# Reordered start-up and ramp: first loads, ramp matmuls, output stores and second-group preparation

A Trainium2 kernel in raw Bass, reviewed for correctness before it was run.

## The reference

~~~python
import numpy as np
import jax
import jax.numpy as jnp
def _softmax(x, axis=-1):
    return jax.nn.softmax(x, axis=axis)
def _gelu(x):
    return jax.nn.gelu(x, approximate=True)
def _silu(x):
    return jax.nn.silu(x)
def _sigmoid(x):
    return jax.nn.sigmoid(x)
def _layernorm(x, axis=-1, eps=1e-05):
    m = jnp.mean(x, axis=axis, keepdims=True)
    v = jnp.var(x, axis=axis, keepdims=True)
    return (x - m) / jnp.sqrt(v + eps)
def _scatter_add(tgt, idx, src, axis=0):
    return tgt.at[idx].add(src)
def _segment_sum(src, seg, n):
    return jax.ops.segment_sum(src, seg, n)
kernel_name = 'mk_cond_resid_d2_seqx_r2_6278c0'
def setup_inputs(seed: int=0):
    np.random.seed(seed)
    _w = jnp.asarray
    def _rec_inputs():
        import jax
        import jax.numpy as jnp
        _rk = jax.random.key(seed)
        x = -7.109e-05 + 0.9999 * jax.random.normal(jax.random.fold_in(_rk, 1), (32, 128, 2048), jnp.float32)
        _lenS = 128 - jax.random.randint(jax.random.fold_in(_rk, 7), (32,), 0, max(1, 128 // 4) + 1, jnp.int32)
        _lenS2 = 128 - jax.random.randint(jax.random.fold_in(_rk, 8), (32,), 0, max(1, 128 // 4) + 1, jnp.int32)
        itok_B_0_15 = jax.random.randint(jax.random.fold_in(_rk, 11), (32,), 0, 16, jnp.int32)
        itok_B_3_7 = jax.random.randint(jax.random.fold_in(_rk, 12), (32,), 3, 8, jnp.int32)
        return (x, itok_B_0_15, itok_B_3_7)
    x, itok_B_0_15, itok_B_3_7 = _rec_inputs()
    def _L0_cond_setup():
        import jax, jax.numpy as jnp
        import numpy as np
        B, C, T = (64, 128, 2048)
        S, D = (16, 128)
        key = jax.random.key(seed)
        k1, k2, k3 = jax.random.split(key, 3)
        x = jax.random.normal(k1, (B, C, T), dtype=jnp.float32)
        condition = jax.random.randint(k2, (B,), 0, S, dtype=jnp.int64)
        bound = float(np.sqrt(6.0 / C))
        weights = jax.random.uniform(k3, (S, C, D), dtype=jnp.float32, minval=-bound, maxval=bound)
        return {'x': x, 'condition': condition, 'weights': weights}
    _L0_cond_all = _L0_cond_setup()
    _L0_cond_in = {k: v for k, v in _L0_cond_all.items() if k in ('weights',)}
    del _L0_cond_all
    def _L1_cond_setup():
        import jax, jax.numpy as jnp
        import numpy as np
        MAX_LORAS, OUT, IN = (8, 2048, 2048)
        B, S = (4, 1024)
        key = jax.random.key(seed)
        k1, k2, k3 = jax.random.split(key, 3)
        x = jax.random.normal(k1, (B, S, IN), dtype=jnp.float32)
        weight = jax.random.normal(k2, (MAX_LORAS, OUT, IN), dtype=jnp.float32) * 0.02
        adapter_ids = jax.random.randint(k3, (B,), 0, MAX_LORAS, dtype=jnp.int32)
        return {'x': x, 'weight': weight, 'adapter_ids': adapter_ids}
    _L1_cond_all = _L1_cond_setup()
    _L1_cond_in = {k: v for k, v in _L1_cond_all.items() if k in ('weight',)}
    del _L1_cond_all
    return {'x': x, 'itok_B_0_15': itok_B_0_15, 'itok_B_3_7': itok_B_3_7, 'L0_cond_weights': _L0_cond_in['weights'], 'L1_cond_weight': _L1_cond_in['weight']}
def reference(x, itok_B_0_15, itok_B_3_7, L0_cond_weights, L1_cond_weight):
    import jax
    import jax.numpy as jnp
    def _L0_cond_ref(x, condition, weights):
        import jax, jax.numpy as jnp
        import numpy as np
        B, C, T = (64, 128, 2048)
        S, D = (16, 128)
        W = weights[condition]
        return jnp.einsum('bct,bcd->bdt', x, W)
    def _L1_cond_ref(x, weight, adapter_ids):
        import jax, jax.numpy as jnp
        import numpy as np
        MAX_LORAS, OUT, IN = (8, 2048, 2048)
        B, S = (4, 1024)
        w = weight[adapter_ids]
        return jnp.einsum('bsi,boi->bso', x, w)
    x = x + _L0_cond_ref(x, itok_B_0_15, L0_cond_weights)
    x = x + _L1_cond_ref(x, L1_cond_weight, itok_B_3_7)
    return x
_drawn_inputs = setup_inputs
def setup_inputs(seed=0):
    import zlib
    import numpy as np
    out = dict(_drawn_inputs(seed))
    spreads = {}
    factors = {}
    for name, (base, spread) in spreads.items():
        noise = np.random.default_rng([zlib.crc32(name.encode()), seed]).standard_normal(out[name].shape)
        drawn = base * np.exp(spread * noise) if base else spread * noise
        out[name] = jnp.asarray(drawn.astype(out[name].dtype))
    for name, factor in factors.items():
        out[name] = (out[name] * factor).astype(out[name].dtype)
    return out
~~~

## The kernel before

This version passed the check below.

~~~python
from contextlib import ExitStack
import concourse.bass as bass
from concourse import mybir
F32 = mybir.dt.float32
F32R = mybir.dt.float32r
I32 = mybir.dt.int32
ALU = mybir.AluOpType
COPY = mybir.ActivationFunctionType.Copy
AX_X = mybir.AxisListType.X
ds = bass.ds
P = 128
B = 32
T = 2048
NC = 512
CHUNKS = T // NC
STEPS = CHUNKS * B
KB = T // P
SQ = 32
QUAD = P // SQ
PIECES = 4
KP = KB // PIECES
PF = SQ * KP
XF = T // QUAD
OA = NC // SQ
WBUF = KB * NC
HALF = KP * NC // 2
RAMP = 4
AHEAD = 2
UP, DOWN = (0, 1), (2, 3)
XQ = T // PIECES
EXPERTS = 8
MAXQ = 32
DMA = 16
def build(nc, x, cond, adapter, w0, w1, out):
    ctx = ExitStack()
    with ctx:
        def sb(name, shape, dt=F32):
            return ctx.enter_context(nc.sbuf_tensor(name, shape, dt))
        def ps(name, shape):
            return ctx.enter_context(nc.psum_tensor(name, shape, F32))
        def sem(name):
            return ctx.enter_context(nc.semaphore(name))
        w_high = sb("w_high", [P, 2 * WBUF], F32R)
        w_low = sb("w_low", [P, 2 * WBUF], F32R)
        w_nat = [sb(f"w_nat{s}", [P, OA * PF]) for s in range(2)]
        w_turn = [sb(f"w_turn{s}", [P, KP * NC]) for s in range(2)]
        x_nat = sb("x_nat", [P, QUAD * XF])
        x_turn = sb("x_turn", [P, KB * P])
        x_high = [sb(f"x_high{s}", [P, KB * P], F32R) for s in range(2)]
        x_low = [sb(f"x_low{s}", [P, KB * P], F32R) for s in range(2)]
        z_raw = sb("z_raw", [P, NC])
        z_high = sb("z_high", [P, NC], F32R)
        z_low = sb("z_low", [P, NC], F32R)
        a_full = [sb(f"a_full{s}", [P, P]) for s in range(2)]
        a_high = sb("a_high", [P, P], F32R)
        a_low = sb("a_low", [P, P], F32R)
        out_sb = [sb(f"out_sb{s}", [P, NC]) for s in range(2)]
        ident = sb("ident", [P, P])
        chunk_seq, counting, key_row, not_before, at_step, own, before, before_group, hot = (
            x_turn[:, i * P:(i + 1) * P] for i in range(9))
        by_group = hot[:, 0:2 * MAXQ]
        grid = x_turn[:, 9 * P:9 * P + EXPERTS * B].rearrange("p (e b) -> p e b", b=B)
        has = x_turn[:, 11 * P:11 * P + EXPERTS * B].rearrange("p (e b) -> p e b", b=B)
        small = x_turn[:, 13 * P:15 * P]
        counts, score, expert_no = (small[:, i * EXPERTS:(i + 1) * EXPERTS] for i in range(3))
        from_last, other, place, in_first, order = (small[:, 32 + i * B:32 + (i + 1) * B] for i in range(5))
        lead = small[0:1, 32 + 5 * B:32 + 5 * B + 8]
        part_i = sb("part_i", [P, 1], I32)
        seq_i = sb("seq_i", [P, 1], I32)
        quad_i = sb("quad_i", [P, 1], I32)
        ids_row = sb("ids_row", [P, B], I32)
        cond_i = sb("cond_i", [P, 1], I32)
        expert_i = sb("expert_i", [P, 1], I32)
        best_i = sb("best_i", [P, 1], I32)
        first_e = sb("first_e", [P, 1], I32)
        cols = sb("cols", [P, 16])
        COLS = ["seq", "cond", "result", "group", "first_row", "first_eye", "one",
                "quad", "key", "group_key", "rank", "start", "first", "row", "next_group", "expert"]
        def col(first, last=None):
            return cols[:, COLS.index(first):COLS.index(last or first) + 1]
        SEQ, COND, RESULT, GROUP = range(4)
        step_tab = sb("step_tab", [4, STEPS + 2], I32)
        buffer_tab = sb("buffer_tab", [4, STEPS + 2], I32)
        ROW, EYE, FIRST = range(3)
        group_tab = sb("group_tab", [3, 2 * MAXQ + 2], I32)
        first_row_tab = sb("first_row_tab", [1, 1], I32)
        first_seq_tab = sb("first_seq_tab", [1, 8], I32)
        z_ps = [ps(f"z_ps{s}", [P, NC]) for s in range(RAMP)]
        out_ps = ps("out_ps", [P, NC])
        group_ps, group_tab_ps, step_ps = z_ps[1][:, 0:1], z_ps[1][0:3, P:P + 2 * MAXQ], z_ps[0][0:4, 0:STEPS]
        ids_loaded = sem("ids_loaded")
        own_loaded = sem("own_loaded")
        consts_made = sem("consts_made")
        sort_step = sem("sort_step")
        sort_mm = sem("sort_mm")
        first_known = sem("first_known")
        tables_made = sem("tables_made")
        w_loaded = [sem(f"w_loaded{s}") for s in range(2)]
        w_diag = sem("w_diag")
        w_half_turned = sem("w_half_turned")
        w_turned = sem("w_turned")
        w_rounded = sem("w_rounded")
        w_ready = sem("w_ready")
        xq_loaded = [sem(f"xq_loaded{s}") for s in range(RAMP)]
        xq_turned = sem("xq_turned")
        xq_high_made = sem("xq_high_made")
        xq_split = sem("xq_split")
        x_loaded = sem("x_loaded")
        x_turned = sem("x_turned")
        x_high_made = sem("x_high_made")
        x_split = sem("x_split")
        a_loaded = [sem(f"a_loaded{s}") for s in range(2)]
        a_ready = sem("a_ready")
        a_high_made = sem("a_high_made")
        a_split = sem("a_split")
        gemm_done = sem("gemm_done")
        z_copied = sem("z_copied")
        z_split = sem("z_split")
        out_made = sem("out_made")
        out_copied = sem("out_copied")
        out_stored = [sem(f"out_stored{s}") for s in range(2)]
        ramp_high = [x_high[0][:], x_high[1][:]] + [w_high[:, WBUF + s * T:WBUF + (s + 1) * T] for s in (2, 3)]
        ramp_low = [x_low[0][:], x_low[1][:]] + [w_low[:, WBUF + s * T:WBUF + (s + 1) * T] for s in (2, 3)]
        block = ctx.enter_context(nc.Block())
        def by_step(eng, row, t, most, tab=step_tab):
            return eng.value_load(tab[row:row + 1, ds(t, 1)], min_val=0, max_val=most)
        def of_group(eng, row, q, most, least=0):
            return eng.value_load(group_tab[row:row + 1, ds(q, 1)], min_val=least, max_val=most)
        def count_groups(eng):
            return by_step(eng, GROUP, STEPS - 1, MAXQ - 1) + 1
        def load_sequence(eng, b):
            for j in range(QUAD):
                eng.dma_start(x_nat[j * SQ:(j + 1) * SQ, :].rearrange("p (a f) -> p a f", a=QUAD),
                              x[ds(b, 1), :, j * XF:(j + 1) * XF].rearrange("o (a p) f -> p (o a) f", p=SQ))\
                    .then_inc(x_loaded, DMA)
        rows = w1.rearrange("e o i -> (e o) i")
        def first_row(eng):
            return eng.value_load(first_row_tab[:], min_val=0, max_val=rows.shape[0] - NC)
        def first_seq(eng, s):
            return eng.value_load(first_seq_tab[:, s:s + 1], min_val=0, max_val=B - 1)
        def load_piece(eng, m, row, quads):
            chunk = rows[ds(row, NC), :].rearrange("(a p) i -> p a i", p=SQ)
            for j in quads:
                i0 = j * XF + m * PF
                eng.dma_start(w_nat[m % 2][j * SQ:(j + 1) * SQ, :].rearrange("p (a f) -> p a f", f=PF),
                              chunk[:, :, i0:i0 + PF]).then_inc(w_loaded[m % 2], DMA)
        def load_x_quarter(eng, m, s, b, quads):
            for j in quads:
                i0 = j * XF + m * PF
                eng.dma_start(x_nat[j * SQ:(j + 1) * SQ, s * XQ:(s + 1) * XQ].rearrange("p (a f) -> p a f", a=QUAD),
                              x[ds(b, 1), :, i0:i0 + PF].rearrange("o (a p) f -> p (o a) f", p=SQ))\
                    .then_inc(xq_loaded[s], DMA)
        @block.sync
        def _(sp):
            sp.dma_start(ids_row[:], adapter.partition_broadcast(P)).then_inc(ids_loaded, DMA)
            sp.dma_start(cond_i[:], bass.AP(cond.tensor, 0, [[0, CHUNKS], [1, B], [1, 1]])).then_inc(own_loaded, DMA)
            sp.dma_start(expert_i[:], bass.AP(adapter.tensor, 0, [[0, CHUNKS], [1, B], [1, 1]])).then_inc(own_loaded, DMA)
            sp.wait_ge(first_known, 1)
            row0 = first_row(sp)
            load_piece(sp, 0, row0, UP)
            sp.wait_ge(first_known, 2)
            seqs = {}
            for s in (0, 2):
                seqs[s] = first_seq(sp, s)
                load_x_quarter(sp, 0, s, seqs[s], UP + DOWN)
            for m in range(1, PIECES):
                sp.wait_ge(w_turned, m + 1)
                load_piece(sp, m, row0, UP + DOWN)
                for s in (0, 2):
                    sp.wait_ge(xq_turned, (m - 1) * RAMP + s + 1)
                    load_x_quarter(sp, m, s, seqs[s], UP + DOWN)
            sp.wait_ge(tables_made, 2)
            row1 = of_group(sp, ROW, 1, rows.shape[0] - NC)
            for i in range(AHEAD):
                b = by_step(sp, SEQ, RAMP + i, B - 1)
                for m in range(PIECES):
                    if i == 0:
                        sp.wait_ge(xq_turned, (PIECES - 1) * RAMP + m + 1)
                    else:
                        sp.wait_ge(x_turned, 2 * (RAMP + i - 1) + m // 2 + 1)
                    load_x_quarter(sp, m, m, b, UP + DOWN)
                sp.wait_ge(w_turned, PIECES + i + 1)
                load_piece(sp, i, row1, UP + DOWN)
            for m in range(AHEAD, PIECES):
                sp.wait_ge(w_turned, PIECES + m + 1)
                load_piece(sp, m, row1, UP + DOWN)
            with sp.Fori(2, count_groups(sp)) as q:
                row = of_group(sp, ROW, q, rows.shape[0] - NC)
                for m in range(PIECES):
                    sp.wait_ge(w_turned, q * PIECES + m + 1)
                    load_piece(sp, m, row, UP + DOWN)
        @block.gpsimd
        def _(pool):
            pool.sem_inc(x_split, 2 * RAMP)
            nc.gpsimd.iota(grid, [[1, EXPERTS], [0, B]], channel_multiplier=0,
                           allow_small_or_imprecise_dtypes=True).then_inc(consts_made, 1)
            nc.gpsimd.iota(expert_no, [[1, EXPERTS]], channel_multiplier=0,
                           allow_small_or_imprecise_dtypes=True).then_inc(consts_made, 1)
            nc.gpsimd.iota(from_last, [[-1, B]], base=B, channel_multiplier=0,
                           allow_small_or_imprecise_dtypes=True).then_inc(consts_made, 1)
            nc.gpsimd.memset(ident[:], 0.0).then_inc(consts_made, 1)
            nc.gpsimd.iota(chunk_seq.rearrange("p (c b) -> p c b", b=B), [[512, CHUNKS], [1, B]], channel_multiplier=0,
                           allow_small_or_imprecise_dtypes=True).then_inc(consts_made, 1)
            nc.gpsimd.iota(counting, [[1, P]], channel_multiplier=0,
                           allow_small_or_imprecise_dtypes=True).then_inc(consts_made, 1)
            nc.gpsimd.iota(part_i[:], [[0, 1]], channel_multiplier=1).then_inc(consts_made, 1)
            pool.wait_ge(consts_made, 4)
            nc.gpsimd.affine_select(out=ident[:], in_=ident[:], compare_op=ALU.not_equal, fill=1.0, base=0,
                                    pattern=[[-1, P]], channel_multiplier=1).then_inc(consts_made, 1)
            pool.wait_ge(consts_made, CONSTS)
            def x_rest(t, s, halves=(0, 1)):
                for h in halves:
                    half = slice(h * T // 2, (h + 1) * T // 2)
                    pool.wait_ge(x_high_made, t * 2 + (h + 1))
                    nc.gpsimd.tensor_tensor(x_low[s][:, half], x_turn[:, half], x_high[s][:, half], ALU.subtract)\
                        .then_inc(x_split, 1)
            def z_rest(t):
                pool.wait_ge(z_copied, 2 * t + 2)
                nc.gpsimd.tensor_tensor(z_low[:], z_raw[:], z_high[:], ALU.subtract).then_inc(z_split, 1)
            def add_eye(s, loads):
                pool.wait_ge(a_loaded[s], loads * DMA)
                nc.gpsimd.tensor_tensor(a_full[s][:], a_full[s][:], ident[:], ALU.add).then_inc(a_ready, 1)
            def a_rest(t, s):
                pool.wait_ge(a_high_made, t + 1)
                nc.gpsimd.tensor_tensor(a_low[:], a_full[s][:], a_high[:], ALU.subtract).then_inc(a_split, 1)
            for m in range(PIECES):
                for s in range(RAMP):
                    part = slice(m * XQ, (m + 1) * XQ)
                    pool.wait_ge(xq_high_made, m * RAMP + s + 1)
                    nc.gpsimd.tensor_tensor(ramp_low[s][:, part], x_turn[:, s * XQ:(s + 1) * XQ], ramp_high[s][:, part],
                                            ALU.subtract).then_inc(xq_split, 1)
                if m == 0:
                    add_eye(0, 1)
                if m == 1:
                    a_rest(0, 0)
                    add_eye(1, 1)
            z_rest(0)
            x_rest(4, 0, (0,))
            a_rest(1, 1)
            z_rest(1)
            x_rest(4, 0, (1,))
            add_eye(0, 2)
            a_rest(2, 0)
            z_rest(2)
            add_eye(1, 2)
            a_rest(3, 1)
            z_rest(3)
            x_rest(5, 1)
            add_eye(0, 3)
            a_rest(4, 0)
            with pool.Fori(RAMP // 2, STEPS // 2 - 1) as p:
                for s in (1, 0):
                    t = 2 * p + (2 - s)
                    z_rest(t - 1)
                    x_rest(t + 1, 1 - s)
                    add_eye(s, p + (2 - s))
                    a_rest(t, s)
            z_rest(STEPS - 2)
            add_eye(1, STEPS // 2)
            a_rest(STEPS - 1, 1)
        @block.scalar
        def _(act):
            act.sem_inc(out_copied, 1)
            act.sem_inc(x_loaded, (RAMP + AHEAD) * QUAD * DMA)
            act.sem_inc(x_high_made, 2 * RAMP)
            def load_x(t):
                load_sequence(act, by_step(act, SEQ, t, B - 1))
            def load_a(t, s):
                c = by_step(act, COND, t, w0.shape[0] - 1)
                act.dma_start(a_full[s][:], w0[ds(c, 1), :, :].rearrange("o c d -> (o c) d"))\
                    .then_inc(a_loaded[s], DMA)
            def take_x(t, s):
                for h in range(2):
                    half = slice(h * T // 2, (h + 1) * T // 2)
                    act.wait_ge(x_turned, t * 2 + (h + 1))
                    nc.scalar.activation(x_high[s][:, half], x_turn[:, half], COPY).then_inc(x_high_made, 1)
            def take_z(t, s, raw=True):
                act.wait_ge(gemm_done, t + 2)
                if raw:
                    nc.scalar.activation(z_raw[:], z_ps[s][:], COPY).then_inc(z_copied, 1)
                nc.scalar.activation(z_high[:], z_ps[s][:], COPY).then_inc(z_copied, 1)
            def take_out(t, s, stored):
                at = by_step(act, RESULT, t, B * P * T - NC)
                if stored is not None:
                    act.wait_ge(out_stored[s], stored * DMA)
                act.wait_ge(out_made, t + 1)
                nc.scalar.activation(out_sb[s][:], out_ps[:], COPY).then_inc(out_copied, 1)
                act.wait_ge(out_copied, t + 2)
                act.dma_start(bass.AP(out.tensor, at, [[T, P], [1, NC]]), out_sb[s][:]).then_inc(out_stored[s], DMA)
            def take_a(t, s):
                act.wait_ge(a_ready, t + 1)
                nc.scalar.activation(a_high[:], a_full[s][:], COPY).then_inc(a_high_made, 1)
            def beside(t, s, stored, more=True):
                take_z(t - 1, 1 - s)
                if more:
                    take_x(t + 1, 1 - s)
                    load_x(t + 2)
                    act.wait_ge(a_split, t)
                    load_a(t + 1, 1 - s)
                take_out(t - 1, 1 - s, stored)
                take_a(t, s)
            act.wait_ge(consts_made, CONSTS)
            nc.scalar.activation(out_sb[0][:, 0:1], ident[:, 0:1], COPY)
            act.wait_ge(first_known, 1)
            load_piece(act, 0, first_row(act), DOWN)
            act.wait_ge(first_known, 2)
            seqs = {}
            for s in (1, 3):
                seqs[s] = first_seq(act, s)
                load_x_quarter(act, 0, s, seqs[s], DOWN + UP)
            def round_w(m, h):
                if h == 0:
                    act.wait_ge(w_half_turned, m + 1)
                else:
                    act.wait_ge(w_turned, m + 3)
                at = m * KP * NC + h * HALF
                nc.scalar.activation(w_high[:, at:at + HALF], w_turn[m % 2][:, h * HALF:(h + 1) * HALF], COPY)\
                    .then_inc(w_rounded, 1)
            def round_x_quarter(m, s):
                act.wait_ge(xq_turned, m * RAMP + s + 1)
                nc.scalar.activation(ramp_high[s][:, m * XQ:(m + 1) * XQ], x_turn[:, s * XQ:(s + 1) * XQ], COPY)\
                    .then_inc(xq_high_made, 1)
            for m in range(PIECES):
                round_w(m, 0)
                round_x_quarter(m, 0)
                round_w(m, 1)
                for s in range(1, RAMP):
                    round_x_quarter(m, s)
                    if s in seqs and m < PIECES - 1:
                        load_x_quarter(act, m + 1, s, seqs[s], DOWN + UP)
                if m == 0:
                    act.wait_ge(tables_made, 2)
                    load_a(0, 0)
                    load_a(1, 1)
                if m == 1:
                    take_a(0, 0)
                if m == 2:
                    act.wait_ge(a_split, 1)
                    load_a(2, 0)
            take_z(0, 0)
            take_x(4, 0)
            take_out(0, 0, None)
            take_a(1, 1)
            act.wait_ge(out_made, 1)
            take_z(1, 1)
            act.wait_ge(a_split, 2)
            load_a(3, 1)
            take_out(1, 1, None)
            take_a(2, 0)
            act.wait_ge(out_made, 2)
            take_z(2, 2)
            take_x(5, 1)
            load_x(6)
            act.wait_ge(a_split, 3)
            load_a(4, 0)
            take_out(2, 0, 1)
            take_a(3, 1)
            act.wait_ge(out_made, 3)
            take_z(3, 3)
            act.wait_ge(a_split, 4)
            load_a(5, 1)
            take_out(3, 1, 1)
            take_a(4, 0)
            with act.Fori(RAMP // 2, STEPS // 2 - 1) as p:
                beside(2 * p + 1, 1, p)
                beside(2 * p + 2, 0, p)
            beside(STEPS - 1, 1, STEPS // 2 - 1, more=False)
            take_z(STEPS - 1, 1, raw=False)
            take_out(STEPS - 1, 1, STEPS // 2 - 1)
            for s in range(2):
                act.wait_ge(out_stored[s], STEPS // 2 * DMA)
        @block.vector
        def _(dve):
            done = [0]
            def link(instruction):
                done[0] += 1
                instruction.then_inc(sort_step, 1)
                dve.wait_ge(sort_step, done[0])
            dve.sem_inc(w_turned, 2)
            dve.sem_inc(x_turned, 2 * RAMP)
            nc.vector.memset(cols[:], 0.0).then_inc(sort_step, 1)
            nc.vector.memset(step_tab[:], 0).then_inc(sort_step, 1)
            done[0] = 2
            dve.wait_ge(consts_made, CONSTS)
            nc.vector.tensor_scalar(seq_i[:], part_i[:], B - 1, None, ALU.bitwise_and).then_inc(sort_step, 1)
            nc.vector.tensor_scalar(quad_i[:], part_i[:], P - B, None, ALU.bitwise_and).then_inc(sort_step, 1)
            done[0] += 2
            dve.wait_ge(sort_step, done[0])
            nc.vector.tensor_copy(col("seq"), seq_i[:]).then_inc(sort_step, 1)
            nc.vector.tensor_copy(col("quad"), quad_i[:]).then_inc(sort_step, 1)
            nc.vector.tensor_scalar(col("result"), quad_i[:], float(NC // B), None, ALU.mult).then_inc(sort_step, 1)
            nc.vector.memset(col("one"), 1.0).then_inc(sort_step, 1)
            done[0] += 4
            dve.wait_ge(sort_step, done[0])
            link(nc.vector.scalar_tensor_tensor(out=col("result"), in0=col("seq"), scalar=float(P * T),
                                                in1=col("result"), op0=ALU.mult, op1=ALU.add))
            dve.wait_ge(ids_loaded, DMA)
            link(nc.vector.tensor_tensor(has, ids_row[:].unsqueeze(1).to_broadcast([P, EXPERTS, B]), grid, ALU.is_equal))
            link(nc.vector.tensor_reduce(counts, has, AX_X, ALU.add))
            link(nc.vector.scalar_tensor_tensor(out=score, in0=counts, scalar=float(EXPERTS), in1=expert_no,
                                                op0=ALU.mult, op1=ALU.add))
            link(nc.vector.tensor_reduce(best_i[:], score, AX_X, ALU.max))
            link(nc.vector.tensor_scalar(first_e[:], best_i[:], EXPERTS - 1, None, ALU.bitwise_and))
            nc.vector.tensor_scalar(first_row_tab[:], first_e[0:1, :], T.bit_length() - 1, None, ALU.logical_shift_left)\
                .then_inc(first_known, 1)
            link(nc.vector.tensor_tensor(in_first, ids_row[:], first_e[:].to_broadcast([P, B]), ALU.is_equal))
            link(nc.vector.tensor_tensor(order, in_first, from_last, ALU.mult))
            link(nc.vector.max(lead, order[0:1, :]))
            nc.vector.tensor_scalar(first_seq_tab[:], lead, -1.0, float(B), ALU.mult, ALU.add).then_inc(first_known, 1)
            link(nc.vector.tensor_tensor(other, ids_row[:], first_e[:].to_broadcast([P, B]), ALU.not_equal))
            link(nc.vector.scalar_tensor_tensor(out=place, in0=ids_row[:], scalar=1.0, in1=other,
                                                op0=ALU.add, op1=ALU.mult))
            link(nc.vector.scalar_tensor_tensor(
                out=key_row.rearrange("p (c b) -> p c b", b=B),
                in0=place.unsqueeze(1).to_broadcast([P, CHUNKS, B]), scalar=float(B),
                in1=chunk_seq.rearrange("p (c b) -> p c b", b=B), op0=ALU.mult, op1=ALU.add))
            link(nc.vector.tensor_tensor(own, key_row, ident[:], ALU.mult))
            link(nc.vector.reduce_sum(col("key"), own, AX_X))
            nc.vector.tensor_scalar(before, key_row, col("key"), None, ALU.is_lt).then_inc(sort_step, 1)
            nc.vector.tensor_tensor(col("group_key"), col("key"), col("seq"), ALU.subtract).then_inc(sort_step, 1)
            nc.vector.tensor_scalar(not_before, key_row, col("key"), None, ALU.is_ge).then_inc(sort_step, 1)
            done[0] += 3
            dve.wait_ge(sort_step, done[0])
            nc.vector.tensor_scalar(before_group, key_row, col("group_key"), None, ALU.is_lt).then_inc(sort_step, 1)
            nc.vector.reduce_sum(col("rank"), before, AX_X).then_inc(sort_step, 1)
            done[0] += 2
            dve.wait_ge(sort_step, done[0])
            link(nc.vector.reduce_sum(col("start"), before_group, AX_X))
            link(nc.vector.tensor_tensor(col("first"), col("rank"), col("start"), ALU.is_equal))
            assert done[0] == RANKED
            nc.vector.tensor_scalar(at_step, counting, col("rank"), None, ALU.is_equal).then_inc(sort_step, 1)
            dve.wait_ge(own_loaded, 2 * DMA)
            nc.vector.tensor_copy(col("cond"), cond_i[:]).then_inc(sort_step, 1)
            nc.vector.tensor_copy(col("expert"), expert_i[:]).then_inc(sort_step, 1)
            nc.vector.tensor_scalar(col("row"), col("quad"), float(NC // B), None, ALU.mult).then_inc(sort_step, 1)
            nc.vector.tensor_tensor(col("first_eye"), col("quad"), col("first"), ALU.mult).then_inc(sort_step, 1)
            done[0] += 5
            dve.wait_ge(sort_step, done[0])
            link(nc.vector.scalar_tensor_tensor(out=col("row"), in0=col("expert"), scalar=float(T),
                                                in1=col("row"), op0=ALU.mult, op1=ALU.add))
            nc.vector.tensor_tensor(col("first_row"), col("row"), col("first"), ALU.mult).then_inc(sort_step, 1)
            dve.wait_ge(sort_mm, 1)
            nc.vector.tensor_scalar(col("group"), group_ps, -1.0, None, ALU.add).then_inc(sort_step, 1)
            nc.vector.tensor_copy(col("next_group"), group_ps).then_inc(sort_step, 1)
            done[0] += 3
            dve.wait_ge(sort_step, done[0])
            nc.vector.tensor_scalar(by_group[:, 0:MAXQ], counting[:, 0:MAXQ], col("group"), None,
                                    ALU.is_equal).then_inc(sort_step, 1)
            nc.vector.tensor_scalar(by_group[:, MAXQ:], counting[:, 0:MAXQ], col("next_group"), None,
                                    ALU.is_ge).then_inc(sort_step, 1)
            done[0] += 2
            assert done[0] == GROUPED
            dve.wait_ge(sort_mm, 2)
            nc.vector.tensor_copy(group_tab[:, 0:2 * MAXQ], group_tab_ps).then_inc(tables_made, 1)
            dve.wait_ge(sort_mm, 3)
            link(nc.vector.tensor_copy(step_tab[:, 0:STEPS], step_ps))
            nc.vector.tensor_scalar(buffer_tab[:], step_tab[:], 1, WBUF.bit_length() - 1, ALU.bitwise_and,
                                    ALU.logical_shift_left).then_inc(tables_made, 1)
            def add_identity(n, m, eye):
                squares = bass.AP(w_nat[m % 2], m * KP * PF, [[OA * PF, P], [PF + SQ, KP], [1, SQ]])
                one = ident[:, ds(eye, SQ)].unsqueeze(1).to_broadcast([P, KP, SQ])
                nc.vector.tensor_tensor(squares, squares, one, ALU.add).then_inc(w_diag, 1)
                dve.wait_ge(w_diag, n + 1)
            def turn(m, r0, r1):
                nat = w_nat[m % 2][:].rearrange("p (a r c) -> p r a c", r=KP, c=SQ)
                turned = w_turn[m % 2][:].rearrange("p (r a c) -> p r a c", r=KP, c=SQ)
                return nc.vector.transpose(turned[:, r0:r1], nat[:, r0:r1])
            def turn_x_by_quarters(i):
                for m in range(PIECES):
                    dve.wait_ge(xq_loaded[m], (PIECES + i + 1) * (QUAD * DMA))
                    if i == 0:
                        dve.wait_ge(xq_split, (PIECES - 1) * RAMP + m + 1)
                    else:
                        dve.wait_ge(x_split, 2 * (RAMP + i - 1) + m // 2 + 1)
                    part = slice(m * XQ, (m + 1) * XQ)
                    turned = nc.vector.transpose(x_turn[:, part].rearrange("p (k a c) -> p k a c", a=QUAD, c=SQ),
                                                 x_nat[:, part].rearrange("p (a k c) -> p k a c", a=QUAD, c=SQ))
                    if m % 2 == 1:
                        turned.then_inc(x_turned, 1)
            def turn_x(t, ahead):
                dve.wait_ge(x_loaded, t * (QUAD * DMA) + (ahead + 1) * (QUAD * DMA))
                for h in range(2):
                    blocks = slice(h * KB // 2, (h + 1) * KB // 2)
                    dve.wait_ge(x_split, t * 2 + (2 * ahead - 1 + h))
                    nc.vector.transpose(x_turn[:].rearrange("p (k a c) -> p k a c", a=QUAD, c=SQ)[:, blocks],
                                        x_nat[:].rearrange("p (a k c) -> p k a c", a=QUAD, c=SQ)[:, blocks])\
                        .then_inc(x_turned, 1)
            def turn_x_quarter(m, s):
                dve.wait_ge(xq_loaded[s], (m + 1) * (QUAD * DMA))
                if m > 0:
                    dve.wait_ge(xq_split, (m - 1) * RAMP + s + 1)
                part = slice(s * XQ, (s + 1) * XQ)
                nc.vector.transpose(x_turn[:, part].rearrange("p (k a c) -> p k a c", a=QUAD, c=SQ),
                                    x_nat[:, part].rearrange("p (a k c) -> p k a c", a=QUAD, c=SQ)).then_inc(xq_turned, 1)
            def low_half(m, h):
                at = m * KP * NC + h * HALF
                dve.wait_ge(w_rounded, 2 * m + h + 1)
                return nc.vector.tensor_tensor(w_low[:, at:at + HALF], w_turn[m % 2][:, h * HALF:(h + 1) * HALF],
                                               w_high[:, at:at + HALF], ALU.subtract)
            for m in range(PIECES):
                dve.wait_ge(w_loaded[m % 2], (m // 2 + 1) * (QUAD * DMA))
                add_identity(m, m, 0)
                if m >= 2:
                    dve.wait_ge(w_ready, m - 1)
                turn(m, 0, KP // 2).then_inc(w_half_turned, 1)
                turn_x_quarter(m, 0)
                turn(m, KP // 2, KP).then_inc(w_turned, 1)
                low_half(m, 0)
                turn_x_quarter(m, 1)
                low_half(m, 1).then_inc(w_ready, 1)
                turn_x_quarter(m, 2)
                turn_x_quarter(m, 3)
            def prepare(q, buf, eye, m):
                n = q * PIECES + m
                at = buf * WBUF + m * KP * NC
                high = w_high[:, at:at + KP * NC]
                low = w_low[:, at:at + KP * NC]
                dve.wait_ge(w_loaded[m % 2], (q * 2 + m // 2 + 1) * (QUAD * DMA))
                add_identity(n, m, eye)
                dve.wait_ge(w_ready, n - 1)
                turn(m, 0, KP).then_inc(w_turned, 1)
                dve.wait_ge(w_turned, n + 3)
                nc.vector.tensor_copy(high, w_turn[m % 2][:]).then_inc(w_rounded, 1)
                dve.wait_ge(w_rounded, n + PIECES + 1)
                nc.vector.tensor_tensor(low, w_turn[m % 2][:], high, ALU.subtract).then_inc(w_ready, 1)
            def turn_ahead(start, end):
                with dve.If(end > start):
                    with dve.Fori(start, end) as t:
                        turn_x(t, 2)
            def beside_first():
                eye = of_group(dve, EYE, 1, P - SQ)
                end = of_group(dve, FIRST, MAXQ + 1, STEPS - 1, RAMP)
                turn_x_by_quarters(0)
                prepare(1, 1, eye, 0)
                turn_x_by_quarters(1)
                prepare(1, 1, eye, 1)
                with dve.If(end > 4):
                    turn_x(4, 2)
                dve.wait_ge(gemm_done, 4)
                prepare(1, 1, eye, 2)
                with dve.If(end > 5):
                    turn_x(5, 2)
                dve.wait_ge(gemm_done, 5)
                prepare(1, 1, eye, 3)
                turn_ahead(6, end)
            def beside(q, buf):
                eye = of_group(dve, EYE, q + 1, P - SQ)
                start = of_group(dve, FIRST, q + MAXQ, STEPS - 1, RAMP)
                end = of_group(dve, FIRST, q + (MAXQ + 1), STEPS - 1, RAMP)
                dve.wait_ge(gemm_done, start + 1)
                for m in range(PIECES):
                    prepare(q + 1, buf, eye, m)
                    if m == 0:
                        turn_x(start, 2)
                    elif m < PIECES - 1:
                        with dve.If(end > start + m):
                            turn_x(start, m + 2)
                    else:
                        turn_ahead(start + m, end)
            beside_first()
            with dve.Fori(1, count_groups(dve) - 1, 2) as q:
                beside(q, 0)
                beside(q + 1, 1)
            last_start = of_group(dve, FIRST, count_groups(dve) + (MAXQ - 1), STEPS - 1, RAMP)
            turn_ahead(last_start, STEPS - 1)
            dve.wait_ge(z_copied, 2 * STEPS - 1)
            nc.vector.tensor_tensor(z_low[:], z_ps[1][:], z_high[:], ALU.subtract).then_inc(z_split, 1)
        @block.tensor
        def _(pe):
            pe.sem_inc(gemm_done, 1)
            pe.wait_ge(sort_step, RANKED)
            nc.tensor.matmul(group_ps, not_before, col("first"), start=True, stop=True).then_inc(sort_mm, 1)
            pe.wait_ge(sort_step, GROUPED)
            nc.tensor.matmul(group_tab_ps, col("first_row", "one"), by_group, start=True, stop=True).then_inc(sort_mm, 1)
            nc.tensor.matmul(step_ps, col("seq", "group"), at_step, start=True, stop=True).then_inc(sort_mm, 1)
            pe.wait_ge(tables_made, 2)
            def of_step(t):
                return by_step(pe, GROUP, t, MAXQ - 1), by_step(pe, GROUP, t, WBUF, buffer_tab)
            def high_passes(t, s, q, at, first=0, end=KB):
                for k in range(first, end):
                    if k % (KB // 2) == 0:
                        pe.wait_ge(x_high_made, t * 2 + (1 + 2 * k // KB))
                    if k % KP == 0:
                        pe.wait_ge(w_ready, q * PIECES + (k // KP + 1))
                    xs = x_high[s][:, k * P:(k + 1) * P]
                    nc.tensor.matmul(z_ps[s][:], xs, w_high[:, ds(at + k * NC, NC)], start=(k == 0), stop=False)
                    nc.tensor.matmul(z_ps[s][:], xs, w_low[:, ds(at + k * NC, NC)], start=False, stop=False)
            def low_pass(t, s, at):
                for k in range(KB):
                    if k % (KB // 2) == 0:
                        pe.wait_ge(x_split, t * 2 + (1 + 2 * k // KB))
                    xs = x_low[s][:, k * P:(k + 1) * P]
                    last = nc.tensor.matmul(z_ps[s][:], xs, w_high[:, ds(at + k * NC, NC)],
                                            start=False, stop=(k == KB - 1))
                last.then_inc(gemm_done, 1)
            def by_a(t, copies):
                pe.wait_ge(z_copied, copies)
                pe.wait_ge(a_split, t + 1)
                pe.wait_ge(out_copied, t + 1)
                nc.tensor.matmul(out_ps[:], a_high[:], z_high[:], start=True, stop=False)
                nc.tensor.matmul(out_ps[:], a_low[:], z_high[:], start=False, stop=False)
                pe.wait_ge(z_split, t + 1)
                nc.tensor.matmul(out_ps[:], a_high[:], z_low[:], start=False, stop=True).then_inc(out_made, 1)
            def step(t, s):
                q, at = of_step(t)
                high_passes(t, s, q, at)
                by_a(t - 1, t * 2)
                low_pass(t, s, at)
            def ramp_piece(m, s):
                ks = range(m * KP, (m + 1) * KP)
                pe.wait_ge(xq_high_made, m * RAMP + s + 1)
                for k in ks:
                    if k % (KP // 2) == 0:
                        pe.wait_ge(w_rounded, 2 * k // KP + 1)
                    nc.tensor.matmul(z_ps[s][:], ramp_high[s][:, k * P:(k + 1) * P], w_high[:, k * NC:(k + 1) * NC],
                                     start=(k == 0), stop=False)
                pe.wait_ge(xq_split, m * RAMP + s + 1)
                for k in ks:
                    nc.tensor.matmul(z_ps[s][:], ramp_low[s][:, k * P:(k + 1) * P], w_high[:, k * NC:(k + 1) * NC],
                                     start=False, stop=False)
                pe.wait_ge(w_ready, m + 1)
                for k in ks:
                    last = nc.tensor.matmul(z_ps[s][:], ramp_high[s][:, k * P:(k + 1) * P], w_low[:, k * NC:(k + 1) * NC],
                                            start=False, stop=(k == KB - 1))
                return last
            for m in range(PIECES - 1):
                for s in range(RAMP):
                    ramp_piece(m, s)
            for s in range(RAMP):
                if s == RAMP - 1:
                    by_a(0, 2)
                ramp_piece(PIECES - 1, s).then_inc(gemm_done, 1)
            q, at = of_step(RAMP)
            high_passes(RAMP, 0, q, at, 0, KP)
            by_a(1, 4)
            high_passes(RAMP, 0, q, at, KP, 3 * KP)
            by_a(2, 6)
            high_passes(RAMP, 0, q, at, 3 * KP)
            low_pass(RAMP, 0, at)
            by_a(3, 8)
            with nc.Fori(RAMP // 2, STEPS // 2 - 1, engines=(mybir.EngineType.PE,), hint_back_edge=True) as p:
                step(2 * p + 1, 1)
                step(2 * p + 2, 0)
            step(STEPS - 1, 1)
            by_a(STEPS - 1, 2 * STEPS - 1)
CONSTS = 8
RANKED = 29
GROUPED = 40
_INS = ["x", "itok_B_0_15", "itok_B_3_7", "L0_cond_weights", "L1_cond_weight"]
def kernel(**inputs):
    import numpy as np
    import concourse.bacc as bacc
    from concourse.bass_utils import run_bass_kernel_spmd
    nc = bacc.Bacc("TRN2", target_bir_lowering=False, num_devices=1, dynamic_dma_scratch_size=1024)
    arrays, args = {}, []
    for name in _INS:
        a = np.ascontiguousarray(inputs[name])
        arrays[f"in_{name}"] = a
        args.append(nc.dram_tensor(f"in_{name}", a.shape, mybir.dt.from_np(a.dtype), kind="ExternalInput").ap())
    args.append(nc.dram_tensor("out", (B, P, T), F32, kind="ExternalOutput").ap())
    build(nc, *args)
    r = run_bass_kernel_spmd(nc, [arrays], core_ids=[0])
    return r.results[0]["out"]
~~~

## The change

The change shortens the start of the kernel. The first quarter of x is turned ahead of the first weight piece, all of that piece comes through the scalar queue, and later loads are held back so that they do not take bandwidth from it. The tensor engine works through the first piece in halves as they become ready. The first three output stores are issued after the next step's z has been taken, and the second group's weights are prepared only once both look-ahead sequences have been turned and the ramp's z splits are done.

~~~diff
--- before.py
+++ after.py
@@ -25,9 +25,9 @@
 WBUF = KB * NC
 HALF = KP * NC // 2
 RAMP = 4
 AHEAD = 2
-UP, DOWN = (0, 1), (2, 3)
+FORTH, BACK = (0, 2, 1, 3), (2, 0, 3, 1)
 XQ = T // PIECES
 EXPERTS = 8
 MAXQ = 32
 DMA = 16
@@ -154,22 +154,21 @@
         def _(sp):
             sp.dma_start(ids_row[:], adapter.partition_broadcast(P)).then_inc(ids_loaded, DMA)
             sp.dma_start(cond_i[:], bass.AP(cond.tensor, 0, [[0, CHUNKS], [1, B], [1, 1]])).then_inc(own_loaded, DMA)
             sp.dma_start(expert_i[:], bass.AP(adapter.tensor, 0, [[0, CHUNKS], [1, B], [1, 1]])).then_inc(own_loaded, DMA)
-            sp.wait_ge(first_known, 1)
+            sp.wait_ge(first_known, 2)
+            seqs = {0: first_seq(sp, 0)}
+            load_x_quarter(sp, 0, 0, seqs[0], FORTH)
             row0 = first_row(sp)
-            load_piece(sp, 0, row0, UP)
-            sp.wait_ge(first_known, 2)
-            seqs = {}
-            for s in (0, 2):
-                seqs[s] = first_seq(sp, s)
-                load_x_quarter(sp, 0, s, seqs[s], UP + DOWN)
+            seqs[2] = first_seq(sp, 2)
+            sp.wait_ge(w_loaded[0], 2 * DMA)
+            load_x_quarter(sp, 0, 2, seqs[2], FORTH)
             for m in range(1, PIECES):
                 sp.wait_ge(w_turned, m + 1)
-                load_piece(sp, m, row0, UP + DOWN)
+                load_piece(sp, m, row0, FORTH)
                 for s in (0, 2):
                     sp.wait_ge(xq_turned, (m - 1) * RAMP + s + 1)
-                    load_x_quarter(sp, m, s, seqs[s], UP + DOWN)
+                    load_x_quarter(sp, m, s, seqs[s], FORTH)
             sp.wait_ge(tables_made, 2)
             row1 = of_group(sp, ROW, 1, rows.shape[0] - NC)
             for i in range(AHEAD):
                 b = by_step(sp, SEQ, RAMP + i, B - 1)
@@ -177,19 +176,19 @@
                     if i == 0:
                         sp.wait_ge(xq_turned, (PIECES - 1) * RAMP + m + 1)
                     else:
                         sp.wait_ge(x_turned, 2 * (RAMP + i - 1) + m // 2 + 1)
-                    load_x_quarter(sp, m, m, b, UP + DOWN)
-                sp.wait_ge(w_turned, PIECES + i + 1)
-                load_piece(sp, i, row1, UP + DOWN)
-            for m in range(AHEAD, PIECES):
+                    load_x_quarter(sp, m, m, b, FORTH)
+            for m in range(PIECES):
+                if m == 1:
+                    sp.wait_ge(x_loaded, (RAMP + AHEAD + 1) * (QUAD * DMA))
                 sp.wait_ge(w_turned, PIECES + m + 1)
-                load_piece(sp, m, row1, UP + DOWN)
+                load_piece(sp, m, row1, FORTH)
             with sp.Fori(2, count_groups(sp)) as q:
                 row = of_group(sp, ROW, q, rows.shape[0] - NC)
                 for m in range(PIECES):
                     sp.wait_ge(w_turned, q * PIECES + m + 1)
-                    load_piece(sp, m, row, UP + DOWN)
+                    load_piece(sp, m, row, FORTH)
         @block.gpsimd
         def _(pool):
             pool.sem_inc(x_split, 2 * RAMP)
             nc.gpsimd.iota(grid, [[1, EXPERTS], [0, B]], channel_multiplier=0,
@@ -233,20 +232,20 @@
                     add_eye(0, 1)
                 if m == 1:
                     a_rest(0, 0)
                     add_eye(1, 1)
+            add_eye(0, 2)
             z_rest(0)
-            x_rest(4, 0, (0,))
+            x_rest(4, 0)
             a_rest(1, 1)
             z_rest(1)
-            x_rest(4, 0, (1,))
-            add_eye(0, 2)
             a_rest(2, 0)
             z_rest(2)
             add_eye(1, 2)
+            x_rest(5, 1, (0,))
             a_rest(3, 1)
             z_rest(3)
-            x_rest(5, 1)
+            x_rest(5, 1, (1,))
             add_eye(0, 3)
             a_rest(4, 0)
             with pool.Fori(RAMP // 2, STEPS // 2 - 1) as p:
                 for s in (1, 0):
@@ -278,14 +277,16 @@
                 act.wait_ge(gemm_done, t + 2)
                 if raw:
                     nc.scalar.activation(z_raw[:], z_ps[s][:], COPY).then_inc(z_copied, 1)
                 nc.scalar.activation(z_high[:], z_ps[s][:], COPY).then_inc(z_copied, 1)
-            def take_out(t, s, stored):
+            def evict(t, s, stored):
                 at = by_step(act, RESULT, t, B * P * T - NC)
                 if stored is not None:
                     act.wait_ge(out_stored[s], stored * DMA)
                 act.wait_ge(out_made, t + 1)
                 nc.scalar.activation(out_sb[s][:], out_ps[:], COPY).then_inc(out_copied, 1)
+                return at
+            def store(t, s, at):
                 act.wait_ge(out_copied, t + 2)
                 act.dma_start(bass.AP(out.tensor, at, [[T, P], [1, NC]]), out_sb[s][:]).then_inc(out_stored[s], DMA)
             def take_a(t, s):
                 act.wait_ge(a_ready, t + 1)
@@ -296,19 +297,17 @@
                     take_x(t + 1, 1 - s)
                     load_x(t + 2)
                     act.wait_ge(a_split, t)
                     load_a(t + 1, 1 - s)
-                take_out(t - 1, 1 - s, stored)
+                store(t - 1, 1 - s, evict(t - 1, 1 - s, stored))
                 take_a(t, s)
             act.wait_ge(consts_made, CONSTS)
             nc.scalar.activation(out_sb[0][:, 0:1], ident[:, 0:1], COPY)
             act.wait_ge(first_known, 1)
-            load_piece(act, 0, first_row(act), DOWN)
+            load_piece(act, 0, first_row(act), BACK)
             act.wait_ge(first_known, 2)
-            seqs = {}
-            for s in (1, 3):
-                seqs[s] = first_seq(act, s)
-                load_x_quarter(act, 0, s, seqs[s], DOWN + UP)
+            seqs = {s: first_seq(act, s) for s in (1, 3)}
+            load_x_quarter(act, 0, 1, seqs[1], BACK)
             def round_w(m, h):
                 if h == 0:
                     act.wait_ge(w_half_turned, m + 1)
                 else:
@@ -320,15 +319,20 @@
                 act.wait_ge(xq_turned, m * RAMP + s + 1)
                 nc.scalar.activation(ramp_high[s][:, m * XQ:(m + 1) * XQ], x_turn[:, s * XQ:(s + 1) * XQ], COPY)\
                     .then_inc(xq_high_made, 1)
             for m in range(PIECES):
+                if m == 0:
+                    round_x_quarter(m, 0)
                 round_w(m, 0)
-                round_x_quarter(m, 0)
+                if m > 0:
+                    round_x_quarter(m, 0)
                 round_w(m, 1)
                 for s in range(1, RAMP):
                     round_x_quarter(m, s)
+                    if m == 0 and s == 1:
+                        load_x_quarter(act, 0, 3, seqs[3], BACK)
                     if s in seqs and m < PIECES - 1:
-                        load_x_quarter(act, m + 1, s, seqs[s], DOWN + UP)
+                        load_x_quarter(act, m + 1, s, seqs[s], BACK)
                 if m == 0:
                     act.wait_ge(tables_made, 2)
                     load_a(0, 0)
                     load_a(1, 1)
@@ -338,36 +342,37 @@
                     act.wait_ge(a_split, 1)
                     load_a(2, 0)
             take_z(0, 0)
             take_x(4, 0)
-            take_out(0, 0, None)
+            at = evict(0, 0, None)
             take_a(1, 1)
-            act.wait_ge(out_made, 1)
             take_z(1, 1)
+            store(0, 0, at)
             act.wait_ge(a_split, 2)
             load_a(3, 1)
-            take_out(1, 1, None)
+            at = evict(1, 1, None)
             take_a(2, 0)
-            act.wait_ge(out_made, 2)
             take_z(2, 2)
+            store(1, 1, at)
             take_x(5, 1)
             load_x(6)
             act.wait_ge(a_split, 3)
             load_a(4, 0)
-            take_out(2, 0, 1)
+            at = evict(2, 0, 1)
             take_a(3, 1)
-            act.wait_ge(out_made, 3)
             take_z(3, 3)
+            store(2, 0, at)
             act.wait_ge(a_split, 4)
             load_a(5, 1)
-            take_out(3, 1, 1)
+            at = evict(3, 1, 1)
             take_a(4, 0)
+            store(3, 1, at)
             with act.Fori(RAMP // 2, STEPS // 2 - 1) as p:
                 beside(2 * p + 1, 1, p)
                 beside(2 * p + 2, 0, p)
             beside(STEPS - 1, 1, STEPS // 2 - 1, more=False)
             take_z(STEPS - 1, 1, raw=False)
-            take_out(STEPS - 1, 1, STEPS // 2 - 1)
+            store(STEPS - 1, 1, evict(STEPS - 1, 1, STEPS // 2 - 1))
             for s in range(2):
                 act.wait_ge(out_stored[s], STEPS // 2 * DMA)
         @block.vector
         def _(dve):
@@ -497,17 +502,23 @@
                 dve.wait_ge(w_rounded, 2 * m + h + 1)
                 return nc.vector.tensor_tensor(w_low[:, at:at + HALF], w_turn[m % 2][:, h * HALF:(h + 1) * HALF],
                                                w_high[:, at:at + HALF], ALU.subtract)
             for m in range(PIECES):
+                if m == 0:
+                    turn_x_quarter(m, 0)
                 dve.wait_ge(w_loaded[m % 2], (m // 2 + 1) * (QUAD * DMA))
                 add_identity(m, m, 0)
                 if m >= 2:
                     dve.wait_ge(w_ready, m - 1)
                 turn(m, 0, KP // 2).then_inc(w_half_turned, 1)
-                turn_x_quarter(m, 0)
+                if m > 0:
+                    turn_x_quarter(m, 0)
                 turn(m, KP // 2, KP).then_inc(w_turned, 1)
+                if m == 0:
+                    turn_x_quarter(m, 1)
                 low_half(m, 0)
-                turn_x_quarter(m, 1)
+                if m > 0:
+                    turn_x_quarter(m, 1)
                 low_half(m, 1).then_inc(w_ready, 1)
                 turn_x_quarter(m, 2)
                 turn_x_quarter(m, 3)
             def prepare(q, buf, eye, m):
@@ -530,10 +541,11 @@
             def beside_first():
                 eye = of_group(dve, EYE, 1, P - SQ)
                 end = of_group(dve, FIRST, MAXQ + 1, STEPS - 1, RAMP)
                 turn_x_by_quarters(0)
+                turn_x_by_quarters(1)
+                dve.wait_ge(z_split, RAMP)
                 prepare(1, 1, eye, 0)
-                turn_x_by_quarters(1)
                 prepare(1, 1, eye, 1)
                 with dve.If(end > 4):
                     turn_x(4, 2)
                 dve.wait_ge(gemm_done, 4)
@@ -605,26 +617,39 @@
                 q, at = of_step(t)
                 high_passes(t, s, q, at)
                 by_a(t - 1, t * 2)
                 low_pass(t, s, at)
+            def x_by_w(xs, ws, m, s, halves, stop=False):
+                for k in range(m * KP + halves[0] * KP // 2, m * KP + (halves[-1] + 1) * KP // 2):
+                    if ws is w_high and xs is ramp_high and k % (KP // 2) == 0:
+                        pe.wait_ge(w_rounded, 2 * k // KP + 1)
+                    last = nc.tensor.matmul(z_ps[s][:], xs[s][:, k * P:(k + 1) * P], ws[:, k * NC:(k + 1) * NC],
+                                            start=(k == 0 and ws is w_high and xs is ramp_high),
+                                            stop=(stop and k == KB - 1))
+                return last
+            def high_high(m, s, halves=(0, 1)):
+                pe.wait_ge(xq_high_made, m * RAMP + s + 1)
+                x_by_w(ramp_high, w_high, m, s, halves)
+            def low_high(m, s, halves=(0, 1)):
+                pe.wait_ge(xq_split, m * RAMP + s + 1)
+                x_by_w(ramp_low, w_high, m, s, halves)
+            def high_low(m, s):
+                pe.wait_ge(w_ready, m + 1)
+                return x_by_w(ramp_high, w_low, m, s, (0, 1), stop=True)
             def ramp_piece(m, s):
-                ks = range(m * KP, (m + 1) * KP)
-                pe.wait_ge(xq_high_made, m * RAMP + s + 1)
-                for k in ks:
-                    if k % (KP // 2) == 0:
-                        pe.wait_ge(w_rounded, 2 * k // KP + 1)
-                    nc.tensor.matmul(z_ps[s][:], ramp_high[s][:, k * P:(k + 1) * P], w_high[:, k * NC:(k + 1) * NC],
-                                     start=(k == 0), stop=False)
-                pe.wait_ge(xq_split, m * RAMP + s + 1)
-                for k in ks:
-                    nc.tensor.matmul(z_ps[s][:], ramp_low[s][:, k * P:(k + 1) * P], w_high[:, k * NC:(k + 1) * NC],
-                                     start=False, stop=False)
-                pe.wait_ge(w_ready, m + 1)
-                for k in ks:
-                    last = nc.tensor.matmul(z_ps[s][:], ramp_high[s][:, k * P:(k + 1) * P], w_low[:, k * NC:(k + 1) * NC],
-                                            start=False, stop=(k == KB - 1))
-                return last
-            for m in range(PIECES - 1):
+                high_high(m, s)
+                low_high(m, s)
+                return high_low(m, s)
+            for h in range(2):
+                high_high(0, 0, (h,))
+                low_high(0, 0, (h,))
+            high_high(0, 1)
+            high_low(0, 0)
+            low_high(0, 1)
+            high_low(0, 1)
+            for s in range(2, RAMP):
+                ramp_piece(0, s)
+            for m in range(1, PIECES - 1):
                 for s in range(RAMP):
                     ramp_piece(m, s)
             for s in range(RAMP):
                 if s == RAMP - 1:
~~~

## The check

The check is the build for the chip, then a run in the instruction-level simulator with its race detector on. The run must end, and the outputs must be finite and agree with the reference within bounds. The ways it can end:

A. it passes
B. a data race: two accesses to the same memory (SBUF, PSUM or DRAM) that nothing orders, a PSUM bank conflict among them
C. a semaphore race: a wait that different increments can meet, or an increment or clear that is not ordered with a wait and can change what the wait sees
D. deadlock or hang: instructions wait on each other for ever, whether the build finds the cycle, the simulator stops, or the run times out
E. NaN or inf turns up in an output or on the way
F. wrong values: finite, but they differ from the reference by more than the check allows
G. a read of memory that was never written or still holds another tile's data, or an access out of bounds
H. the build refuses the kernel: no space, an operand or instruction that the hardware rules do not allow, or a check of the builder such as low-precision accumulation
I. the chip stops the program with an error

## The review, before the run

**Ramp order.** On DVE, `turn_x_quarter(0, 0)` now precedes the weight piece, and quarter 1 precedes `low_half(0, 0)`. `xq_turned` still counts s = 0, 1, 2, 3. ACT rounds x quarter 0, then both weight halves, then quarters 1 to 3, so `xq_high_made` and `w_rounded` keep their meaning. No wait in this part closes a cycle.

**Early write over the sort scratch.** Quarter 0 of `x_turn` holds `chunk_seq`, `counting`, `key_row` and `not_before`. DVE has passed `sort_mm` 3, and PE reached that only after `GROUPED`, so all readers are done. Safe.

**PE ramp.** With KP = 4 the halves cover k = 0,1 and 2,3. The `w_rounded` waits are 1 and 2. `start` is set only for k = 0 of high-by-high, and `stop` only at k = 15 of high-by-low. Two groups are open at once, but in separate banks. Safe.

**Removed `out_made` waits.** Each `evict(t)` waits for `out_made` t+1 before `take_z(t+1)` and `take_a(t+1)`, so `z_raw`, `z_high` and `a_high` are free. The delayed `store` keeps its `out_copied` wait, and `evict(2, 0, 1)` follows `store(0, 0, at)`. Safe.

**Pool order.** `add_eye(0, 2)` needs `load_a(2, 0)`, issued in ACT's m == 2 trip after `a_split` 1. `x_split` runs 9, 10 for sequence 4 and 11, 12 for sequence 5, as `turn_x_by_quarters(1)` and `turn_x(4, 2)` expect.

**`dve.wait_ge(z_split, RAMP)`.** It needs `take_z(3, 3)`, hence `by_a(1, 4)` and `by_a(2, 6)`, which follow `high_passes(RAMP, ...)`. If step 4 belonged to group 1, that pass would need `w_ready` 5 from the delayed `prepare`, and the engines would lock. Adapter ids take five values over 32 sequences and the commonest is first, so group 0 has at least seven steps. Step 4 has q = 0 and needs only `w_ready` 4. Closed. `take_x(5, 1)` is also fed before this wait.

**`x_loaded` in SP.** The threshold is 7·64 = 448: 384 preset plus all four DMAs of `load_x(6)`. `load_x(7)` cannot start until sequence 6 has been turned, so only `load_x(6)` can meet the wait. ACT issues it after `take_x(5, 1)`, which does not depend on weight piece 1. Safe.

**`w_loaded[0]` in SP.** This place deserves the least trust: `sp.wait_ge(w_loaded[0], 2 * DMA)`. ACT issues the whole first piece with `load_piece(act, 0, first_row(act), BACK)`. That is four DMAs in flight together, each adding 16, 64 in all. SP waits for 32 of those 64. Nothing orders the four completions, so any two can meet the wait. The Trainium skill's page "DMA: Bandwidth & Descriptors" states that completion is not first-in-first-out even per issuing engine. It also says that DMAs in flight on one semaphore can fill each other's count.

No data hangs on the wait. It only delays the load of x quarter 2 into a part of `x_nat` not yet written, and DVE still waits for the full 64 before it reads `w_nat[0]`. So no memory race and no wrong value follow.

The semaphore itself is still waited on at a value that does not identify its increments. Every other DMA wait in the kernel, old or new, takes the complete count of what is in flight. `a_loaded`, `out_stored` and `w_loaded` are kept per slot, which keeps that so. Partial waits elsewhere, such as `sort_step` or `gemm_done`, count one engine's in-order increments. If the detector treats DMAs of one queue as ordered, the kernel passes; if not, it reports this wait.

**Numerics and shapes.** The same products are summed in a slightly different order. `FORTH` and `BACK` both cover all four quads.

Chances: A 0.40, B 0.03, C 0.50, D 0.03, E 0.005, F 0.015, G 0.01, H 0.01, I 0.00.

Forecast: C

## The result

The version failed with a semaphore race.

~~~text
SemaphoreRace: SP (I-3573) waits for semaphore $107 w_loaded0 >= 32, which can be met by Activation (I-894) (incremented it to 16), Activation (I-897) (incremented it to 32) and also by Activation (I-902) (incremented it to 48), Activation (I-907) (incremented it to 64): on hardware the wait may pass after either.
~~~

## The repair

A later version passed the same check. Against the failing version:

~~~diff
--- before.py
+++ after.py
@@ -160,7 +160,7 @@
             load_x_quarter(sp, 0, 0, seqs[0], FORTH)
             row0 = first_row(sp)
             seqs[2] = first_seq(sp, 2)
-            sp.wait_ge(w_loaded[0], 2 * DMA)
+            sp.wait_ge(w_loaded[0], QUAD * DMA)
             load_x_quarter(sp, 0, 2, seqs[2], FORTH)
             for m in range(1, PIECES):
                 sp.wait_ge(w_turned, m + 1)
~~~

## Why

The failing line is in SP's start-up code: `sp.wait_ge(w_loaded[0], 2 * DMA)`. The increments it waits for come from ACT's `load_piece(act, 0, first_row(act), BACK)`. `BACK` is `(2, 0, 3, 1)`, so the loop in `load_piece` issues four DMAs, and each ends with `.then_inc(w_loaded[m % 2], DMA)`. With `DMA = 16`, the semaphore goes from 0 to 64.

No other increment can reach `w_loaded[0]` before SP passes this wait. The next load on that semaphore is piece 2, which SP itself issues later in its own program. The four Activation instructions in the message, taking the count to 16, 32, 48 and 64, are therefore the four DMAs of this one call.

In issue order, the first two DMAs bring the count to 32. Nothing makes them finish in issue order: ACT issues all four with no wait between them. If the third and fourth finish first, the count reaches 32 while the first two are still running. The message says this directly: I-894 and I-897 can meet the wait, and so can I-902 and I-907. A count of 32 out of 64 does not say which transfers it stands for, and that is the semaphore race.

In the version before the change, SP and ACT each issued two quads of this piece. The waits on the semaphore were all DVE's, and the one for this piece, `dve.wait_ge(w_loaded[m % 2], (m // 2 + 1) * (QUAD * DMA))`, takes the full 64 at `m == 0`. The change gave all four quads to ACT and added SP's wait at half of the total.

The repair changes that one line to `sp.wait_ge(w_loaded[0], QUAD * DMA)`. `QUAD` is 4, so the threshold is 64, the sum of everything in flight. Only one set of increments can reach it, whatever order they finish in.

The repair removes the ambiguity and does not hide it, because the wait now has one meaning: the whole piece has landed. It cannot lock, since ACT issues the four loads after waits on `consts_made` and `first_known` only, and neither depends on this point in SP. As nothing else differs between the two versions, the rest of the change needed no correction for this check: the split `evict` and `store`, the new PE order, the `z_split` and `x_loaded` waits.

The repair also gives up the half-way point. SP now issues quarter 2 of x after all of the weight piece has landed. If half-way pacing is wanted, the first two loads could increment a semaphore of their own, with SP waiting for that one's full 32; DVE could then wait for that semaphore as well before it touches the piece, and its thresholds on `w_loaded[0]` would each fall by 32 (not run). What either choice costs in time is not shown.

## On a chip

The ambiguity is real on a chip: the skill page on DMA says that completions are not first-in-first-out even per issuing engine, so SP could pass the wait at a different point from run to run. By the code no wrong data would follow, because the wait only delays SP's later loads: the next two, x quarter 2 and weight piece 1, go into a part of `x_nat` and into `w_nat[1]`, neither used before, the others have waits of their own, and DVE still waits for the full 64 before it touches `w_nat[0]`. No chip run is shown.

## The review in hindsight

The forecast was right and named the exact line. The deciding step was to count both sides: "That is four DMAs in flight together, each adding 16, 64 in all. SP waits for 32 of those 64." It then asked whether anything orders the four completions and found nothing.

It also kept two questions apart. It found that no data hangs on the wait, and still held that a harmless wait can be a semaphore race, so the absence of a memory hazard did not turn into a pass.

The other points were closed with the right outcome, though over the ramp four accumulation groups are open at once, one in each `z_ps` tensor, where the review counts two. The version that passed differs only in this threshold, which agrees with the review's acceptance of the `x_loaded`, `z_split` and `x_split` counts. The one open point was whether the detector orders DMAs of one queue; the message shows that here it does not.

## What to carry to other kernels

For each wait on a DMA semaphore, add up every increment that can be issued before the semaphore reaches the threshold, those already landed included, and compare the sum with the threshold. If the threshold is less than the sum, the wait can be met by different transfers, even when one engine issues them all. Wait for the full sum, or give the part that matters its own semaphore. Check this also for a wait that only paces traffic and guards no data, since the checker refused this one all the same.
